# A change to a kernel

A Trainium2 kernel in Tile. Each change is traced through the code before it is run; then its result is given, and at the end why.

## The inputs

From the reference program:

~~~python
kernel_name = 'mk_adj_preln_d2_adj_512_5e125e'
~~~

The reference program's inputs, by name, type and shape:

~~~text
x: float32 [128, 128, 512]
adj: float32 [128, 128, 128]
L0_gnn_W1: float32 [1024, 512]
L0_gnn_b1: float32 [1024]
L0_gnn_gamma: float32 [1024]
L0_gnn_beta: float32 [1024]
L0_gnn_W2: float32 [512, 1024]
L0_gnn_b2: float32 [512]
L1_gnn_W: float32 [512, 1024]
~~~

## The kernel

This version passes the check below.

~~~python
from contextlib import ExitStack
import concourse.bass as bass
import concourse.tile as tile
from concourse import mybir
from concourse._compat import with_exitstack
FP = mybir.dt.float32
FR = mybir.dt.float32r
AF = mybir.ActivationFunctionType
ALU = mybir.AluOpType
AX = mybir.AxisListType
PSUM = bass.MemoryType.PSUM
DRAM = bass.MemoryType.DRAM
EPS_LN = 1e-5
EPS_DEG = 1e-6
TINY = 1.1754943508222875e-38
DOWN = 1.0 - 2.0**-13
ONE_UP = 1.0 + 2.0**-12
DOWN_12 = 2.0**-12
@with_exitstack
def gnn_kernel(
    ctx: ExitStack,
    tc: tile.TileContext,
    x: bass.AP,
    adj: bass.AP,
    w1t: bass.AP,
    b1: bass.AP,
    gamma: bass.AP,
    beta: bass.AP,
    w2t: bass.AP,
    b2: bass.AP,
    wt: bass.AP,
    out: bass.AP,
):
    nc = tc.nc
    N, C, D = x.shape
    DH = w1t.shape[1]
    P = 128
    B = 32
    Q = P // B
    KD, KH = D // P, DH // P
    assert C == P and D == 512 and DH == 2 * D
    ADD, SUB, MUL, MAX, AND = ALU.add, ALU.subtract, ALU.mult, ALU.max, ALU.bitwise_and
    copy = nc.scalar.activation
    HALVES = slice(0, 512), slice(512, 1024)
    const = ctx.enter_context(tc.tile_pool(name="const", bufs=1))
    left = ctx.enter_context(tc.tile_pool(name="left", bufs=1))
    pool = ctx.enter_context(tc.tile_pool(name="pool", bufs=1))
    dram = ctx.enter_context(tc.tile_pool(name="dram", bufs=3, space=DRAM))
    psum = ctx.enter_context(tc.tile_pool(name="psum", bufs=6, space=PSUM))
    def combine(eng, dst, a, b, op):
        width = 256 if eng is nc.gpsimd else dst.shape[1]
        for c in range(0, dst.shape[1], width):
            s = slice(c, c + width)
            eng.tensor_tensor(dst[:, s], a[:, s], b[:, s], op)
    FILL, FILL_DIFF = [], []
    def fill(columns, diff=False):
        (FILL_DIFF if diff else FILL).append(columns)
    def filled(t, todo):
        while todo:
            columns = todo.pop()
            while columns > 0:
                w = min(columns, 512)
                nc.tensor.matmul(t[:, :w], eps.to_broadcast([P, P]), eps.to_broadcast([P, w]),
                                 start=True, stop=True, skip_group_check=True)
                columns -= w
        return t
    def bank(name):
        return filled(psum.tile([P, 512], FP, tag="w", name=name), FILL)
    def small_bank(name):
        return filled(psum.tile([P, 512], FP, tag="n", name=name, bufs=2), FILL)
    done = set()
    def stage(f):
        def run(g, *a):
            key = f, g, *(v for v in a if type(v) is int)
            if 0 <= g < N and key not in done:
                done.add(key)
                f(g, *a)
        run.f = f
        return run
    SPARE = {}
    def place(p, shape, tag, name, g):
        at = SPARE_AT.get((g, name))
        if at is None:
            return p.tile(shape, FP, tag=tag, name=name)
        part, i = at
        if part not in SPARE:
            SPARE[part] = const.tile([P, 4, 512], FP, tag=part, name=part + "s")
        width = 1
        for v in shape[1:]:
            width *= v
        t = SPARE[part].rearrange("p k c -> p (k c)")[:, 512 * i : 512 * i + width]
        if len(shape) == 3:
            return t.rearrange("p (k c) -> p k c", c=shape[2])
        if len(shape) == 4:
            return t.rearrange("p (i k c) -> p i k c", i=shape[1], c=shape[3])
        return t
    D_, E_ = N - 2, N - 1
    SPARE_AT = {
        (E_, "nb"): ("w10d", 0), (E_, "nt"): ("w10d", 2),
        (E_, "nh"): ("w10h", 0), (E_, "nl"): ("w10h", 2), (E_, "nd"): ("w10l", 0), (D_, "hh"): ("w10l", 2), (D_, "hl"): ("w10l", 3),
        (D_, "hd"): ("w11h", 0), (E_, "hh"): ("w11h", 1), (E_, "hl"): ("w11h", 2), (E_, "hd"): ("w11h", 3),
        (D_, "bh"): ("w11l", 0), (D_, "bl"): ("w11l", 1), (D_, "bd"): ("w11l", 2),
        (E_, "g"): ("w11d", 0), (E_, "h3"): ("w11d", 1), (D_, "gb_t"): ("w11d", 2), (E_, "o"): ("w11d", 3),
    }
    b1_bc = const.tile([P, DH], FP, name="b1_bc")
    b2_bc = const.tile([P, D], FP, name="b2_bc")
    c0 = const.tile([P, D], FP, name="c0")
    gb = const.tile([P, 2, KH], FP, name="gb")
    eps = const.tile([P, 1], FP, name="eps")
    eps_root = const.tile([P, 1], FP, name="eps_root")
    nc.vector.memset(eps, EPS_LN)
    class Half:
        def __init__(self, name):
            self.name = name
            self.raw = const.tile([P, KD, 512], FP, tag=name + "d", name=name + "r")
            self.h, self.l = (const.tile([P, KD, 512], FP, tag=name + m, name=name + m).bitcast(FR)
                              for m in "hl")
            self.d = None
        def high(self, i):
            c = slice(2 * i, 2 * i + 2)
            copy(self.h[:, c], self.raw[:, c], AF.Copy, scale=DOWN / 4096.0)
        def low(self, i):
            c = slice(2 * i, 2 * i + 2)
            nc.vector.scalar_tensor_tensor(self.l[:, c], self.h[:, c], -4096.0, self.raw[:, c], MUL, ADD)
        def rest(self, i, eng=None):
            if self.d is None:
                self.d = const.tile([P, KD, 512], FP, tag=self.name + "d", name=self.name + "d").bitcast(FR)
            if eng:
                if eng is nc.gpsimd:
                    for k in (2 * i, 2 * i + 1):
                        combine(eng, self.d[:, k], self.l[:, k], self.h[:, k], SUB)
                    return
                c = slice(2 * i, 2 * i + 2)
                eng.tensor_tensor(self.d[:, c], self.l[:, c], self.h[:, c], SUB)
                return
            for k in (2 * i, 2 * i + 1):
                b = bank("wd")
                nc.tensor.matmul(b, UNIT[0], self.l[:, k], start=True, stop=False)
                nc.tensor.matmul(b, UNIT[1], self.h[:, k], start=False, stop=True)
                copy(self.d[:, k], b, AF.Copy)
    w1, w2, w3 = ([Half(f"w{n}{i}") for i in range(2)] for n in (1, 2, 3))
    UNIT = []
    def unit():
        t = pool.tile([P, 3, P], FP, tag="anp", name="unit").bitcast(FR)
        zero = pool.tile([P, P], FP, tag="ant", name="zero")
        nc.gpsimd.memset(zero, 0.0)
        for i, v in enumerate((1.0, -1.0)):
            nc.gpsimd.affine_select(out=t[:, i], in_=zero, compare_op=ALU.not_equal, fill=v, base=0,
                                    pattern=[[-1, P]], channel_multiplier=1)
            UNIT.append(t[:, i])
    def load_w1(half, i):
        src = w1t.rearrange("(k p) h -> p k h", p=P)
        c = slice(2 * i, 2 * i + 2)
        nc.sync.dma_start(out=w1[half].raw[:, c], in_=src[:, c, HALVES[half]])
    def load_w2(half):
        src = w2t.rearrange("(j k a) o -> j a k o", j=Q, a=B)
        for j in range(Q):
            nc.sync.dma_start(out=w2[half].raw[B * j : B * (j + 1)],
                              in_=src[j, :, KD * half : KD * (half + 1)])
    def load_w3(half):
        src = wt.rearrange("(n j k a) o -> n j a k o", n=2, j=Q, a=B)
        for j in range(Q):
            nc.sync.dma_start(out=w3[half].raw[B * j : B * (j + 1)], in_=src[1 - half, j])
    def scale_w2(k, eng):
        t = w2[k // KD].raw[:, k % KD]
        if eng is nc.scalar:
            copy(t, t, AF.Copy, scale=vector_of(1, k))
        else:
            eng.tensor_scalar(t, t, vector_of(1, k), None, MUL)
    def load_bias(dst, src):
        nc.sync.dma_start(out=dst, in_=src.partition_broadcast(P))
    def load_affine():
        for j in range(Q):
            for i, v in enumerate((beta, gamma)):
                nc.gpsimd.dma_start(
                    out=gb[B * j : B * (j + 1), i].rearrange("a (l m) -> a l m", m=2),
                    in_=v.rearrange("(l a) (j m) -> j a l m", a=B, j=Q)[j])
    def vector_of(i, k):
        c = 2 * (k % 4) + k // 4
        return gb[:, i, c : c + 1]
    BETA = []
    def beta_row(k):
        if not BETA:
            BETA.append(bank("pc"))
        nc.tensor.matmul(BETA[0], vector_of(0, k).to_broadcast([P, P]), w2[k // KD].raw[:, k % KD],
                         start=(k == 0), stop=(k == KH - 1))
    def beta_out():
        nc.vector.tensor_scalar(c0, BETA[0], DOWN_12, None, MUL)
    X, ADJ, ADJB, ANT = {}, {}, {}, {}
    def load_blocks(dst, src, queue=nc.sync):
        for j in range(Q):
            queue.dma_start(
                out=dst[B * j : B * (j + 1)].rearrange("b (i a) -> b i a", a=B),
                in_=src.rearrange("(i b) (j a) -> j b i a", b=B, a=B)[j],
            )
    @stage
    def load_x(g):
        X[g] = pool.tile([P, D], FP, tag="x", name="x_t", bufs=6)
        nc.sync.dma_start(out=X[g], in_=x[g])
    @stage
    def load_adj(g):
        ADJ[g] = pool.tile([P, P], FP, tag="adj", name="adj_t")
        nc.sync.dma_start(out=ADJ[g], in_=adj[g])
    @stage
    def load_adjb(g, queue=nc.sync):
        ADJB[g] = pool.tile([P, P], FP, tag="adjb", name="adjb", bufs=2)
        load_blocks(ADJB[g], adj[g], queue)
    STATS = {}
    def sums(key, src, junk, width, func=AF.Identity):
        STATS[key] = t = pool.tile([P, 8], FP, tag=f"st{key[0]}", name="st", bufs=2)
        copy(junk, src, func, accum_out=t[:, 0:1])
        copy(t[:, 1:2], t[:, 0:1], AF.Copy, scale=-1.0 / width)
    def spread(key, src, junk, width):
        t = STATS[key]
        copy(junk, src, AF.Square, bias=t[:, 1:2], accum_out=t[:, 2:3])
        copy(t[:, 3:4], t[:, 2:3], AF.Sqrt, bias=eps, scale=1.0 / width)
    @stage
    def scales(g, kind):
        t = STATS[kind, g]
        nc.vector.reciprocal(t[:, 4:5], t[:, 3:4])
        nc.vector.tensor_tensor(t[:, 5:6], t[:, 1:2], t[:, 4:5], MUL)
    def normalise(key, dst, src, func):
        t = STATS.pop(key)
        copy(dst, src, func, bias=t[:, 5:6], scale=t[:, 4:5])
    SB, HT, S, DN, H0, Z, PZ, SPLIT = ({} for _ in range(8))
    @stage
    def mean_operator(g):
        a = ADJ.pop(g)
        deg = pool.tile([P, 1], FP, tag="deg", name="deg", bufs=2)
        nc.vector.tensor_reduce(deg, a, AX.X, ADD)
        nc.vector.tensor_scalar(deg, deg, EPS_DEG, 1.0 / 4096.0, MAX, MUL)
        nc.vector.reciprocal(deg, deg)
        nc.vector.tensor_scalar(a, a, deg, None, MUL)
        ADJ[g] = a
    @stage
    def mean_out(g):
        ANT[g] = trip_out(ADJ.pop(g), "an")
    @stage
    def mean_in(g):
        d = ANT[g]
        ANT[g] = pool.tile([P, P], FP, tag="anb", name="anb")
        load_blocks(ANT[g], d)
    @stage
    def mean_transpose(g):
        anb = ANT[g]
        full = pool.tile([P, P], FP, tag="ant", name="ant")
        nc.vector.transpose(full, anb)
        parts = place(pool, [P, 3, P], "anp", "anp", g).bitcast(FR)
        ANT[g] = h, l, d = [parts[:, i] for i in range(3)]
        copy(h, full, AF.Copy, scale=DOWN / 4096.0)
        def rest():
            nc.vector.scalar_tensor_tensor(l, h, -4096.0, full, MUL, ADD)
            nc.vector.scalar_tensor_tensor(d, h, -4097.0, full, MUL, ADD)
        SPLIT["an", g] = rest
    @stage
    def mean_rest(g):
        SPLIT.pop(("an", g))()
    @stage
    def incidence(g):
        HT[g] = at = pool.tile([P, P], FP, tag="ht", name="adjt")
        nc.vector.transpose(at, ADJB.pop(g))
        SB[g] = sb = pool.tile([P, P + 1], FP, tag="sb", name="sb")
        nc.vector.tensor_scalar(sb[:, P : P + 1], at[:, 0:1], DOWN_12, None, MUL)
        cnt = pool.tile([P, 1], FP, tag="cnt", name="cnt", bufs=2)
        nc.vector.tensor_scalar(at, at, 0.0, None, ALU.not_equal, ADD, accum_out=cnt)
        nc.vector.tensor_scalar(cnt, cnt, 1.0, None, MAX)
        nc.vector.reciprocal(cnt, cnt)
        nc.vector.tensor_scalar(sb[:, :P], at, cnt, None, MUL)
    @stage
    def node_matrix(g):
        ps = small_bank("ps_s")
        nc.tensor.matmul(ps[:, : P + 1], HT.pop(g), SB.pop(g), start=True, stop=True)
        s = pool.tile([P, P + 1], FP, tag="s", name="s", bufs=4)
        copy(s, ps[:, : P + 1], AF.Copy)
        S[g] = s[:, :P]
        DN[g] = s[:, P : P + 1]
    @stage
    def node_scale(g):
        inv = pool.tile([P, 1], FP, tag="inv", name="inv", bufs=2)
        w = DN[g]
        nc.vector.tensor_scalar(inv, w, TINY, None, MAX)
        nc.vector.reciprocal(inv, inv)
        DN[g] = dn = pool.tile([P, 2], FP, tag="dinv", name="dinv", bufs=6)
        nc.vector.scalar_tensor_tensor(dn[:, 0:1], w, 0.0, inv, ALU.is_gt, MUL)
        nc.vector.tensor_scalar(dn[:, 1:2], dn[:, 0:1], ONE_UP, None, MUL)
    @stage
    def x_sums(g, tag="B"):
        H0[g] = pool.tile([P, D], FP, tag=tag, name="h0")
        sums((1, g), X[g], H0[g], D)
    @stage
    def x_spread(g):
        spread((1, g), X[g], H0[g], D)
    @stage
    def x_norm(g):
        normalise((1, g), H0[g], X[g], AF.Relu)
    @stage
    def residual(g, eng=nc.gpsimd):
        combine(eng, X[g], X[g], H0[g], ADD)
        combine(eng, X[g], X[g], b2_bc, ADD)
    @stage
    def conv1_nodes(g):
        PZ[g] = z = small_bank("pz")
        for k in range(KD):
            nc.tensor.matmul(z[:, k * P : (k + 1) * P], H0[g][:, k * P : (k + 1) * P], S[g],
                             start=True, stop=True)
    @stage
    def conv1_high(g, early=False):
        if early:
            z = [left.tile([P, KD, P], FP, tag=f"h{i}", name="z") for i in (1, 2, 3)]
        else:
            z = left.tile([P, 3, KD, P], FP, tag="z", name="z")
            z = [z[:, i] for i in range(3)]
        z = [v.bitcast(FR) for v in z]
        h, l, d = (v.rearrange("p k c -> p (k c)") for v in z)
        pz = PZ.pop(g)
        copy(h, pz, AF.Copy, scale=DOWN)
        Z[g] = [lambda k, v=v: v[:, k, :] for v in z]
        def low():
            nc.vector.tensor_tensor(l, pz, h, SUB)
        def rest():
            nc.vector.scalar_tensor_tensor(d, h, ONE_UP, pz, MUL, SUB)
        PZ[g] = low, rest
    @stage
    def conv1_low(g):
        PZ[g][0]()
    @stage
    def conv1_rest(g):
        PZ.pop(g)[1]()
    def product(left, halves, main, name):
        kk = KD * len(halves)
        def right(m, k):
            return getattr(halves[k // KD], "hld"[m])[:, k % KD, :]
        pm, pd = bank(name + "m"), bank(name + "d")
        for i in range(2):
            for k in range(kk):
                nc.tensor.matmul(pm, left[i](k), right(i, k), start=(i == 0 and k == 0),
                                 stop=(i == 1 and k == kk - 1))
        main(pm)
        filled(pd, FILL_DIFF)
        for k in range(kk):
            nc.tensor.matmul(pd, left[2](k), right(2, k), start=(k == 0),
                             stop=(k == kk - 1), skip_group_check=True)
        return pd
    R, PR, NT, N_LEFT, G, PG, PY, H3, H3T, H_LEFT, GB, PB, OP = ({} for _ in range(13))
    @stage
    def conv1_weights(g, half):
        PR[g, half] = product(Z[g], w1[half : half + 1], lambda pm: PY.update({(g, half): pm}), "r")
    @stage
    def conv1_main(g, half):
        if half == 0:
            R[g] = pool.tile([P, DH], FP, tag="r", name="r")
        copy(R[g][:, HALVES[half]], PY.pop((g, half)), AF.Copy, scale=DN[g][:, 1:2])
    @stage
    def conv1_out(g, half):
        r, dn = R[g][:, HALVES[half]], DN[g]
        nc.vector.scalar_tensor_tensor(r, PR.pop((g, half)), dn[:, 0:1], r, MUL, ADD)
    @stage
    def conv1_bias(g, half, eng=nc.gpsimd):
        r = R[g][:, HALVES[half]]
        combine(eng, r, r, b1_bc[:, HALVES[half]], ADD)
    @stage
    def inner_sums(g):
        sums((2, g), R[g], R[g], DH, AF.Relu)
    @stage
    def inner_spread(g):
        spread((2, g), R[g], pool.tile([P, DH], mybir.dt.bfloat16, tag="junk", name="junk"), DH)
    @stage
    def inner_norm(g):
        normalise((2, g), R[g], R[g], AF.Identity)
    def trip_out(src, name):
        d = dram.tile(list(src.shape), FP, tag=name + "d", name=name + "_scratch")
        nc.sync.dma_start(out=d, in_=src)
        return d
    def trip_in(d, tag, name, g):
        width = d.shape[1]
        t = place(left if tag == "t2" else pool, [P, Q, width // P, B], tag, name + "b", g)
        for j in range(Q):
            nc.sync.dma_start(out=t[B * j : B * (j + 1)].rearrange("b i k a -> b i (k a)"),
                              in_=d.rearrange("(i b) (j e) -> j b i e", b=B, j=Q)[j])
        return t
    def turned(t, tag, name, g):
        nt = place(left, [P, t.shape[2], P], tag, name + "t", g)
        nc.vector.transpose(nt.rearrange("p k (i b) -> p k i b", b=B),
                            t.rearrange("p i k a -> p k i a"))
        return nt
    @stage
    def inner_out(g):
        NT[g] = trip_out(R.pop(g), "n")
    @stage
    def inner_in(g):
        NT[g] = trip_in(NT[g], "t2", "n", g)
    def split_high(key, a, tags):
        h, l, d = ([list(a.shape), tag, key[0] + m] for tag, m in zip(tags, "hld"))
        def part(shape, tag, name):
            return place(left, shape, tag, name, key[1]).bitcast(FR)
        h = part(*h)
        copy(h, a, AF.Copy, scale=DOWN)
        def low(eng=nc.gpsimd):
            SPLIT[key] = part(*l)
            combine(eng, *(v.rearrange("p k c -> p (k c)") if len(v.shape) > 2 else v for v in (SPLIT[key], a, h)), SUB)
        def rest():
            low = SPLIT.pop(key)
            t = part(*d)
            nc.vector.scalar_tensor_tensor(t, h, 2.0**-12, low, MUL, SUB)
            return [lambda k, v=v: v[:, k] for v in (h, low, t)] if len(a.shape) > 2 else (h, low, t)
        return low, rest
    @stage
    def inner_turn(g):
        NT[g] = turned(NT[g], "t1", "n", g)
    @stage
    def inner_high(g):
        NT[g] = split_high(("n", g), NT[g], ("t3", "t2", "t1"))
    @stage
    def inner_low(g, *eng):
        NT[g][0](*eng)
    @stage
    def inner_rest(g):
        N_LEFT[g] = NT.pop(g)[1]()
    def turned_now(key, src, tags, stages):
        done.update((v.f, key[1]) for v in stages)
        k = src.shape[1] // P
        h, l = (place(left, [P, k, P], tag, key[0] + m, key[1]).bitcast(FR) for tag, m in zip(tags, "hl"))
        for i in range(0, k, 4):
            b = bank("pt")
            for n in range(4):
                nc.tensor.transpose(b[:, n * P : (n + 1) * P], src[:, (i + n) * P : (i + n + 1) * P], TURN[0])
            t = b.rearrange("p (n c) -> p n c", n=4)
            copy(h[:, i : i + 4], t, AF.Copy, scale=DOWN)
            nc.vector.tensor_tensor(l[:, i : i + 4], t, h[:, i : i + 4], SUB)
        def rest():
            d = place(left, [P, k, P], tags[2], key[0] + "d", key[1]).bitcast(FR)
            nc.vector.scalar_tensor_tensor(d, h, 2.0**-12, l, MUL, SUB)
            return [lambda n, v=v: v[:, n] for v in (h, l, d)]
        return None, rest
    TURN = []
    def turn_unit():
        t = pool.tile([P, P], FP, tag="ht", name="unit")
        nc.gpsimd.memset(t, 0.0)
        nc.gpsimd.affine_select(out=t, in_=t, compare_op=ALU.not_equal, fill=1.0, base=0,
                                pattern=[[-1, P]], channel_multiplier=1)
        TURN[:] = [t]
    def layer1_norm_now(g):
        done.add((layer1_norm.f, g))
        t = STATS.pop((3, g))
        copy(H3[g].rearrange("c (k j a) -> c j k a", j=Q, a=B), X[g].rearrange("c (j k a) -> c j k a", j=Q, a=B),
             AF.Relu, bias=t[:, 5:6], scale=t[:, 4:5])
    def layer1_now(g):
        H3T[g] = turned_now(("h", g), H3.pop(g), ("h2", "h3", "h1"),
                            (layer1_trip_out, layer1_trip_in, layer1_turn, layer1_high, layer1_low))
    @stage
    def conv2_weights(g):
        PG[g] = product(N_LEFT.pop(g), w2, lambda pm: PY.update({g: pm}), "g")
    @stage
    def conv2_main(g):
        G[g] = t = place(pool, [P, D], "A", "g", g)
        copy(t, PY.pop(g), AF.Copy, scale=ONE_UP)
    @stage
    def conv2_weights_out(g):
        nc.vector.tensor_tensor(G[g], PG.pop(g), G[g], ADD)
    @stage
    def conv2_bias(g, eng=nc.gpsimd):
        combine(eng, G[g], G[g], c0, ADD)
    @stage
    def conv2_nodes(g):
        PY[g] = py = small_bank("py")
        nc.tensor.matmul(py, S.pop(g), G.pop(g), start=True, stop=True)
    @stage
    def conv2_out(g):
        nc.vector.scalar_tensor_tensor(X[g], PY.pop(g), DN.pop(g)[:, 0:1], X[g], MUL, ADD)
    @stage
    def layer1_sums(g):
        H3[g] = place(pool, [P, D], "A", "h3", g)
        sums((3, g), X[g], H3[g], D)
    @stage
    def layer1_spread(g):
        spread((3, g), X[g], H3[g], D)
    @stage
    def layer1_norm(g):
        normalise((3, g), H3[g], X[g], AF.Relu)
    @stage
    def layer1_trip_out(g):
        H3T[g] = trip_out(H3.pop(g), "h")
    @stage
    def layer1_trip_in(g):
        H3T[g] = trip_in(H3T[g], "hbt", "h", g)
    @stage
    def layer1_turn(g):
        H3T[g] = turned(H3T[g], "h1", "h", g)
    @stage
    def layer1_high(g):
        H3T[g] = split_high(("h", g), H3T[g], ("h2", "h3", "h1"))
    @stage
    def layer1_low(g, *eng):
        H3T[g][0](*eng)
    @stage
    def layer1_rest(g):
        H_LEFT[g] = H3T.pop(g)[1]()
    @stage
    def layer1_mean(g):
        PB[g] = product(H_LEFT[g], w3[:1], lambda pm: PY.update({("b", g): pm}), "b")
    @stage
    def layer1_mean_main(g):
        GB[g] = t = place(pool, [P, D], "hbt", "gb_t", g)
        copy(t, PY.pop(("b", g)), AF.Copy, scale=ONE_UP)
    @stage
    def layer1_mean_out(g):
        nc.vector.tensor_tensor(GB[g], PB.pop(g), GB[g], ADD)
    @stage
    def layer1_mean_high(g):
        GB[g] = split_high(("b", g), GB[g], ("h2", "h3", "h1"))
    @stage
    def layer1_mean_low(g, *eng):
        GB[g][0](*eng)
    @stage
    def layer1_mean_rest(g):
        GB[g] = GB[g][1]()
    @stage
    def layer1_self(g):
        OP[g] = product(H_LEFT.pop(g), w3[1:], lambda pm: PY.update({("o", g): pm}), "a")
    @stage
    def layer1_self_main(g):
        o = place(pool, [P, D], "junk", "o", g)
        copy(o, PY.pop(("o", g)), AF.Copy, scale=4096.0 * ONE_UP)
        OP[g] = o, OP[g]
    @stage
    def aggregate(g):
        for i, (left, right) in enumerate(zip(ANT.pop(g), GB.pop(g))):
            nc.tensor.matmul(OP[g] if i == 2 else PY["o", g], left, right, start=False, stop=i > 0,
                             skip_group_check=True)
    @stage
    def layer1_self_out(g):
        o, pd = OP[g]
        nc.vector.scalar_tensor_tensor(o, pd, 4096.0, o, MUL, ADD)
    @stage
    def finish(g):
        o = OP.pop(g)[0]
        nc.vector.scalar_tensor_tensor(o, o, 0.0, X.pop(g), MAX, ADD)
        nc.sync.dma_start(out=out[g], in_=o)
    def step(s):
        layer1_self_main(s - 4)
        conv2_bias(s - 2)
        layer1_high(s - 3)
        x_norm(s + 1)
        node_matrix(s + 1)
        conv2_nodes(s - 2)
        layer1_self_out(s - 4)
        mean_out(s - 3)
        inner_out(s - 1)
        inner_in(s - 1)
        finish(s - 4)
        layer1_low(s - 3)
        load_x(s + 2)
        mean_in(s - 3)
        load_adjb(s + 3)
        conv1_main(s, 0)
        conv2_out(s - 2)
        conv1_nodes(s + 1)
        conv1_weights(s, 1)
        load_adj(s - 2)
        layer1_sums(s - 2)
        layer1_spread(s - 2)
        layer1_rest(s - 3)
        conv1_out(s, 0)
        conv1_main(s, 1)
        layer1_mean(s - 3)
        inner_turn(s - 1)
        scales(s - 2, 3)
        layer1_self(s - 3)
        conv1_high(s + 1)
        conv1_out(s, 1)
        residual(s + 1)
        inner_high(s - 1)
        layer1_norm(s - 2)
        layer1_mean_main(s - 3)
        conv1_low(s + 1)
        conv1_bias(s, 0)
        mean_transpose(s - 3)
        conv1_bias(s, 1)
        inner_low(s - 1)
        layer1_mean_out(s - 3)
        layer1_trip_out(s - 2)
        inner_sums(s)
        layer1_mean_high(s - 3)
        conv1_rest(s + 1)
        mean_operator(s - 2)
        node_scale(s + 1)
        inner_spread(s)
        scales(s, 2)
        inner_rest(s - 1)
        conv2_weights(s - 1)
        layer1_mean_low(s - 3)
        mean_rest(s - 3)
        layer1_mean_rest(s - 3)
        incidence(s + 2)
        aggregate(s - 3)
        conv1_weights(s + 1, 0)
        x_sums(s + 2)
        inner_norm(s)
        x_spread(s + 2)
        conv2_main(s - 1)
        layer1_trip_in(s - 2)
        conv2_weights_out(s - 1)
        layer1_turn(s - 2)
        scales(s + 2, 1)
    def head():
        copy(eps_root, eps, AF.Sqrt)
        load_x(0)
        load_adjb(2)
        load_w1(0, 0)
        load_w1(0, 1)
        load_w1(1, 0)
        load_w1(1, 1)
        load_affine()
        unit()
        load_adjb(0, nc.scalar)
        load_adjb(1)
        load_x(1)
        x_sums(0)
        load_adj(0)
        x_spread(0)
        scales(0, 1)
        load_w2(0)
        load_w2(1)
        load_bias(b2_bc, b2)
        x_norm(0)
        w1[0].high(0)
        w1[0].high(1)
        load_x(2)
        incidence(0)
        w1[0].low(0)
        fill(2944)
        node_matrix(0)
        conv1_nodes(0)
        w1[0].low(1)
        w1[1].high(0)
        conv1_high(0)
        w1[1].high(1)
        w1[0].rest(0, nc.vector)
        load_bias(b1_bc, b1)
        conv1_low(0)
        conv1_rest(0)
        x_sums(1, "A")
        x_spread(1)
        node_scale(0)
        w1[0].rest(1, nc.vector)
        scales(1, 1)
        w1[1].low(1)
        fill(512)
        x_norm(1)
        incidence(1)
        w1[1].low(0)
        conv1_weights(0, 0)
        conv1_main(0, 0)
        beta_row(0)
        scale_w2(0, nc.scalar)
        node_matrix(1)
        beta_row(1)
        scale_w2(1, nc.scalar)
        w1[1].rest(0, nc.vector)
        w1[1].rest(1, nc.vector)
        w2[0].high(0)
        conv1_nodes(1)
        conv1_high(1, True)
        conv1_weights(0, 1)
        conv1_low(1)
        conv1_rest(1)
        beta_row(2)
        beta_row(3)
        conv1_main(0, 1)
        conv1_out(0, 0)
        scale_w2(2, nc.vector)
        load_adjb(3)
        scale_w2(3, nc.vector)
        conv1_weights(1, 0)
        conv1_bias(0, 0, nc.vector)
        w2[0].high(1)
        conv1_out(0, 1)
        conv1_bias(0, 1, nc.vector)
        beta_row(4)
        load_w3(1)
        load_w3(0)
        beta_row(5)
        beta_row(6)
        node_scale(1)
        residual(0)
        beta_row(7)
        inner_sums(0)
        conv1_weights(1, 1)
        w2[0].low(1)
        inner_spread(0)
        scale_w2(5, nc.vector)
        scale_w2(4, nc.vector)
        scales(0, 2)
        scale_w2(6, nc.vector)
        x_sums(2)
        scale_w2(7, nc.vector)
        w2[0].low(0)
        incidence(2)
        fill(256)
        inner_norm(0)
        inner_out(0)
        x_spread(2)
        scales(2, 1)
        w2[1].high(0)
        w2[1].low(0)
        node_matrix(2)
        x_norm(2)
        node_scale(2)
        w2[1].high(1)
        load_adjb(4)
        fill(384)
        conv1_nodes(2)
        conv1_main(1, 0)
        conv1_main(1, 1)
        conv1_high(2)
        w2[0].rest(1)
        conv1_low(2)
        conv1_rest(2)
        beta_out()
        inner_in(0)
        inner_turn(0)
        residual(1)
        conv1_out(1, 0)
        w3[0].high(0)
        fill(512)
        load_x(3)
        conv1_out(1, 1)
        w2[1].low(1)
        load_x(4)
        conv1_bias(1, 0, nc.vector)
        inner_high(0)
        conv1_weights(2, 0)
        conv1_bias(1, 1, nc.vector)
        conv1_weights(2, 1)
        inner_low(0, nc.vector)
        w2[0].rest(0)
        inner_sums(1)
        inner_spread(1)
        x_sums(3)
        w2[1].rest(0, nc.vector)
        scales(1, 2)
        inner_norm(1)
        inner_out(1)
        inner_rest(0)
        load_adjb(5)
        w3[0].high(1)
        w2[1].rest(1, nc.vector)
        incidence(3)
        conv2_weights(0)
        x_spread(3)
        fill(256)
        node_matrix(3)
        scales(3, 1)
        x_norm(3)
        residual(2)
        node_scale(3)
        conv2_main(0)
        conv1_main(2, 0)
        conv2_weights_out(0)
        conv1_nodes(3)
        conv2_bias(0, nc.vector)
        fill(384)
        conv2_nodes(0)
        conv1_high(3, True)
        fill(384)
        conv1_low(3)
        conv1_rest(3)
        conv2_out(0)
        conv1_weights(3, 0)
        conv1_main(2, 1)
        conv1_out(2, 0)
        conv1_bias(2, 0, nc.vector)
        layer1_sums(0)
        layer1_spread(0)
        inner_in(1)
        inner_turn(1)
        conv1_out(2, 1)
        inner_high(1)
        scales(0, 3)
        inner_low(1, nc.vector)
        inner_rest(1)
        layer1_norm(0)
        w3[1].high(0)
        conv2_weights(1)
        layer1_trip_out(0)
        mean_operator(0)
        conv1_bias(2, 1, nc.vector)
        inner_sums(2)
        inner_spread(2)
        w3[0].low(1)
        scales(2, 2)
        conv2_main(1)
        inner_norm(2)
        conv2_weights_out(1)
        conv2_bias(1, nc.vector)
        inner_out(2)
        mean_out(0)
        w3[1].low(0)
        fill(1024)
        conv2_nodes(1)
        w3[0].low(0)
        conv1_weights(3, 1)
        layer1_trip_in(0)
        w3[1].high(1)
        mean_in(0)
        residual(3)
        load_adj(1)
        x_sums(4)
        x_spread(4)
        scales(4, 1)
        x_norm(4)
        incidence(4)
        conv2_out(1)
        layer1_turn(0)
        w3[1].low(1)
        layer1_high(0)
        fill(384)
        node_matrix(4)
        node_scale(4)
        inner_in(2)
        w3[0].rest(0, nc.vector)
        layer1_low(0, nc.vector)
        w3[0].rest(1)
        layer1_rest(0)
        w3[1].rest(0)
        w3[1].rest(1)
        load_adjb(6)
        load_x(5)
        mean_transpose(0)
    def tail():
        a, b, c, d, e = range(N - 5, N)
        layer1_self_main(a)
        inner_out(d)
        turn_unit()
        layer1_high(b)
        conv2_bias(c, nc.vector)
        conv2_nodes(c)
        mean_out(b)
        inner_in(d)
        layer1_self_out(a)
        layer1_low(b, nc.vector)
        conv1_main(e, 0)
        finish(a)
        conv1_weights(e, 1)
        conv2_out(c)
        layer1_sums(c)
        layer1_spread(c)
        load_adj(c)
        layer1_rest(b)
        inner_turn(d)
        conv1_out(e, 0)
        conv1_main(e, 1)
        inner_high(d)
        layer1_mean(b)
        scales(c, 3)
        layer1_self(b)
        conv1_out(e, 1)
        mean_in(b)
        conv1_bias(e, 0, nc.vector)
        layer1_mean_main(b)
        mean_transpose(b)
        layer1_norm(c)
        conv1_bias(e, 1, nc.vector)
        inner_low(d, nc.vector)
        layer1_mean_out(b)
        mean_operator(c)
        inner_sums(e)
        layer1_mean_high(b)
        inner_spread(e)
        layer1_mean_low(b, nc.vector)
        scales(e, 2)
        inner_rest(d)
        inner_norm(e)
        conv2_weights(d)
        mean_rest(b)
        layer1_trip_out(c)
        layer1_mean_rest(b)
        conv2_main(d)
        aggregate(b)
        layer1_trip_in(c)
        conv2_weights_out(d)
        layer1_self_main(b)
        layer1_turn(c)
        layer1_high(c)
        fill(512)
        conv2_bias(d, nc.vector)
        inner_out(e)
        conv2_nodes(d)
        layer1_self_out(b)
        mean_out(c)
        inner_in(e)
        mean_in(c)
        layer1_low(c, nc.vector)
        conv2_out(d)
        load_adj(d)
        layer1_rest(c)
        layer1_sums(d)
        layer1_spread(d)
        layer1_mean(c)
        inner_turn(e)
        finish(b)
        scales(d, 3)
        inner_high(e)
        layer1_self(c)
        layer1_norm(d)
        mean_transpose(c)
        layer1_mean_main(c)
        layer1_trip_out(d)
        layer1_mean_out(c)
        mean_operator(d)
        layer1_mean_high(c)
        inner_low(e)
        inner_rest(e)
        mean_rest(c)
        layer1_mean_low(c, nc.vector)
        conv2_weights(e)
        layer1_mean_rest(c)
        conv2_main(e)
        mean_out(d)
        conv2_weights_out(e)
        layer1_trip_in(d)
        aggregate(c)
        layer1_turn(d)
        layer1_self_main(c)
        layer1_high(d)
        conv2_bias(e)
        fill(640)
        layer1_low(d)
        conv2_nodes(e)
        layer1_self_out(c)
        mean_in(d)
        conv2_out(e)
        layer1_rest(d)
        load_adj(e)
        layer1_mean(d)
        layer1_sums(e)
        finish(c)
        layer1_spread(e)
        layer1_mean_main(d)
        layer1_self(d)
        scales(e, 3)
        mean_transpose(d)
        layer1_mean_out(d)
        layer1_mean_high(d)
        mean_rest(d)
        layer1_norm_now(e)
        layer1_mean_low(d, nc.vector)
        layer1_mean_rest(d)
        aggregate(d)
        mean_operator(e)
        layer1_self_main(d)
        mean_out(e)
        mean_in(e)
        layer1_now(e)
        layer1_self_out(d)
        fill(1408)
        layer1_rest(e)
        layer1_mean(e)
        finish(d)
        layer1_mean_main(e)
        layer1_mean_out(e)
        mean_transpose(e)
        layer1_self(e)
        mean_rest(e)
        layer1_mean_high(e)
        layer1_mean_low(e, nc.vector)
        layer1_mean_rest(e)
        aggregate(e)
        layer1_self_main(e)
        layer1_self_out(e)
        finish(e)
    with tc.manual_schedule():
        head()
        for s in range(-4, N - 1):
            step(s)
        tail()
_OUT = ((128, 128, 512), "float32")
def kernel(x, adj, L0_gnn_W1, L0_gnn_b1, L0_gnn_gamma, L0_gnn_beta, L0_gnn_W2, L0_gnn_b2, L1_gnn_W):
    import numpy as np
    import concourse.bacc as bacc
    from concourse.bass_utils import run_bass_kernel_spmd
    given = {
        "x": np.asarray(x),
        "adj": np.asarray(adj),
        "w1t": np.asarray(L0_gnn_W1).T,
        "b1": np.asarray(L0_gnn_b1),
        "gamma": np.asarray(L0_gnn_gamma).reshape(-1, 128).T,
        "beta": np.asarray(L0_gnn_beta).reshape(-1, 128).T,
        "w2t": np.asarray(L0_gnn_W2).T,
        "b2": np.asarray(L0_gnn_b2),
        "wt": np.asarray(L1_gnn_W).T,
    }
    nc = bacc.Bacc("TRN2", target_bir_lowering=False, num_devices=1)
    arrays, args = {}, []
    for name, a in given.items():
        a = np.ascontiguousarray(a)
        arrays[f"in_{name}_dram"] = a
        args.append(nc.dram_tensor(f"in_{name}_dram", a.shape, mybir.dt.from_np(a.dtype), kind="ExternalInput").ap())
    shape, dtype = _OUT
    args.append(nc.dram_tensor("out_dram", shape, mybir.dt.from_np(np.dtype(dtype)), kind="ExternalOutput").ap())
    with tile.TileContext(nc) as tc:
        gnn_kernel(tc, *args)
    r = run_bass_kernel_spmd(nc, [arrays], core_ids=[0])
    return r.results[0]["out_dram"]
~~~

## The check

Each version is built for the chip and then run in the instruction-level simulator with its race detector on. The run must end, and the outputs must be finite and agree with the reference within bounds. A version can fail by a data race, a semaphore race, a deadlock, NaN or inf, wrong values, a read of memory that it has not written, or a refusal by the build. The simulator fills memory that was never written with NaN and refuses most reads of bytes that still belong to an earlier tile. Tile gives a tile its slot at its first write; tiles of one tag take their slots in the order in which the code first writes them, while other ready work may be reordered; a deadlock over slots is found when the kernel is built.

## Change 1, to the kernel above

~~~diff
--- before.py
+++ after.py
@@ -96,6 +96,7 @@
         return t
     D_, E_ = N - 2, N - 1
     SPARE_AT = {
+        (1, "r"): ("w30h", 0), (2, "r"): ("w30l", 0), (3, "r"): ("w31h", 0),
         (E_, "nb"): ("w10d", 0), (E_, "nt"): ("w10d", 2),
         (E_, "nh"): ("w10h", 0), (E_, "nl"): ("w10h", 2), (E_, "nd"): ("w10l", 0), (D_, "hh"): ("w10l", 2), (D_, "hl"): ("w10l", 3),
         (D_, "hd"): ("w11h", 0), (E_, "hh"): ("w11h", 1), (E_, "hl"): ("w11h", 2), (E_, "hd"): ("w11h", 3),
@@ -113,18 +114,20 @@
         def __init__(self, name):
             self.name = name
             self.raw = const.tile([P, KD, 512], FP, tag=name + "d", name=name + "r")
-            self.h, self.l = (const.tile([P, KD, 512], FP, tag=name + m, name=name + m).bitcast(FR)
-                              for m in "hl")
-            self.d = None
+            self.h = self.l = self.d = None
+        def part(self, m):
+            if getattr(self, m) is None:
+                t = const.tile([P, KD, 512], FP, tag=self.name + m, name=self.name + m).bitcast(FR)
+                setattr(self, m, t)
+            return getattr(self, m)
         def high(self, i):
             c = slice(2 * i, 2 * i + 2)
-            copy(self.h[:, c], self.raw[:, c], AF.Copy, scale=DOWN / 4096.0)
+            copy(self.part("h")[:, c], self.raw[:, c], AF.Copy, scale=DOWN / 4096.0)
         def low(self, i):
             c = slice(2 * i, 2 * i + 2)
-            nc.vector.scalar_tensor_tensor(self.l[:, c], self.h[:, c], -4096.0, self.raw[:, c], MUL, ADD)
+            nc.vector.scalar_tensor_tensor(self.part("l")[:, c], self.h[:, c], -4096.0, self.raw[:, c], MUL, ADD)
         def rest(self, i, eng=None):
-            if self.d is None:
-                self.d = const.tile([P, KD, 512], FP, tag=self.name + "d", name=self.name + "d").bitcast(FR)
+            self.part("d")
             if eng:
                 if eng is nc.gpsimd:
                     for k in (2 * i, 2 * i + 1):
@@ -348,7 +351,7 @@
     @stage
     def conv1_main(g, half):
         if half == 0:
-            R[g] = pool.tile([P, DH], FP, tag="r", name="r")
+            R[g] = place(pool, [P, DH], "r", "r", g)
         copy(R[g][:, HALVES[half]], PY.pop((g, half)), AF.Copy, scale=DN[g][:, 1:2])
     @stage
     def conv1_out(g, half):
@@ -828,7 +831,130 @@
         load_x(5)
         mean_transpose(0)
     def tail():
-        a, b, c, d, e = range(N - 5, N)
+        y, z, a, b, c, d, e = range(N - 7, N)
+        layer1_self_main(y)
+        conv2_bias(a)
+        layer1_high(z)
+        x_norm(d)
+        node_matrix(d)
+        conv2_nodes(a)
+        layer1_self_out(y)
+        mean_out(z)
+        inner_out(b)
+        inner_in(b)
+        finish(y)
+        layer1_low(z)
+        load_x(e)
+        mean_in(z)
+        conv1_main(c, 0)
+        conv2_out(a)
+        conv1_nodes(d)
+        conv1_weights(c, 1)
+        load_adj(a)
+        layer1_sums(a)
+        layer1_spread(a)
+        layer1_rest(z)
+        conv1_out(c, 0)
+        conv1_main(c, 1)
+        layer1_mean(z)
+        inner_turn(b)
+        scales(a, 3)
+        layer1_self(z)
+        conv1_high(d)
+        conv1_out(c, 1)
+        residual(d)
+        inner_high(b)
+        layer1_norm(a)
+        layer1_mean_main(z)
+        conv1_low(d)
+        conv1_bias(c, 0)
+        mean_transpose(z)
+        conv1_bias(c, 1)
+        inner_low(b)
+        layer1_mean_out(z)
+        layer1_trip_out(a)
+        inner_sums(c)
+        layer1_mean_high(z)
+        conv1_rest(d)
+        mean_operator(a)
+        node_scale(d)
+        inner_spread(c)
+        scales(c, 2)
+        inner_rest(b)
+        conv2_weights(b)
+        layer1_mean_low(z)
+        mean_rest(z)
+        layer1_mean_rest(z)
+        incidence(e)
+        aggregate(z)
+        conv1_weights(d, 0)
+        x_sums(e)
+        inner_norm(c)
+        x_spread(e)
+        conv2_main(b)
+        layer1_trip_in(a)
+        conv2_weights_out(b)
+        layer1_turn(a)
+        scales(e, 1)
+        layer1_self_main(z)
+        conv2_bias(b)
+        layer1_high(a)
+        x_norm(e)
+        node_matrix(e)
+        conv2_nodes(b)
+        layer1_self_out(z)
+        mean_out(a)
+        inner_out(c)
+        inner_in(c)
+        finish(z)
+        layer1_low(a)
+        mean_in(a)
+        conv1_main(d, 0)
+        conv2_out(b)
+        conv1_nodes(e)
+        conv1_weights(d, 1)
+        load_adj(b)
+        layer1_sums(b)
+        layer1_spread(b)
+        layer1_rest(a)
+        conv1_out(d, 0)
+        conv1_main(d, 1)
+        layer1_mean(a)
+        inner_turn(c)
+        scales(b, 3)
+        layer1_self(a)
+        conv1_high(e)
+        conv1_out(d, 1)
+        residual(e)
+        inner_high(c)
+        layer1_norm(b)
+        layer1_mean_main(a)
+        conv1_low(e)
+        conv1_bias(d, 0)
+        mean_transpose(a)
+        conv1_bias(d, 1)
+        inner_low(c)
+        layer1_mean_out(a)
+        layer1_trip_out(b)
+        inner_sums(d)
+        layer1_mean_high(a)
+        conv1_rest(e)
+        mean_operator(b)
+        node_scale(e)
+        inner_spread(d)
+        scales(d, 2)
+        inner_rest(c)
+        conv2_weights(c)
+        layer1_mean_low(a)
+        mean_rest(a)
+        layer1_mean_rest(a)
+        aggregate(a)
+        conv1_weights(e, 0)
+        inner_norm(d)
+        conv2_main(c)
+        layer1_trip_in(b)
+        conv2_weights_out(c)
+        layer1_turn(b)
         layer1_self_main(a)
         inner_out(d)
         turn_unit()
@@ -971,7 +1097,7 @@
         finish(e)
     with tc.manual_schedule():
         head()
-        for s in range(-4, N - 1):
+        for s in range(3, N - 3):
             step(s)
         tail()
 _OUT = ((128, 128, 512), "float32")
~~~

### Trace

1. The diff, hunk by hunk.
   - `SPARE_AT` gains `(1, "r"): ("w30h", 0)`, `(2, "r"): ("w30l", 0)` and `(3, "r"): ("w31h", 0)`. These are tags of the one-buffer pool `const`.
   - `Half.__init__` no longer makes the `h` and `l` tiles. `part(m)` makes `h`, `l` or `d` at first use, under tag `name + m`.
   - `high`, `low` and `rest` go through `part`.
   - `conv1_main` takes `R[g]` from `place(pool, [P, DH], "r", "r", g)`.
   - `tail` gets the bodies of two steps written out, with `y, z, a, b, c, d, e`.
   - The loop becomes `range(3, N - 3)`. `head` has no hunk: the line offsets between the third and fourth hunks (348 to 351, 828 to 831) agree with nothing changed between them.

2. Does the loop change lose work? `_OUT` gives N = 128. The old trips were s = -4..126; the new ones are 3..124, and the tail spells out 125 and 126.
   - For s = 2 the stages with a graph in range are `conv2_bias(0)`, `x_norm(3)`, `node_matrix(3)`, `inner_out(1)`, `load_x(4)`, `load_adjb(5)`, `conv1_main(2, 0/1)`, `conv1_weights(3, 0)`, `inner_norm(2)`, `mean_operator(0)`, `incidence(4)`, `conv2_main(1)`, `layer1_turn(0)`, `scales(4, 1)` and their neighbours. Each has a call in `head`, so `done` made it a no-op.
   - Earlier trips touch smaller graph numbers and are equally empty. Dropping -4..2 changes nothing.

3. Do the spelled-out steps match s = 125 and 126? With N = 128, y..e = 121..127.
   - For s = 125, `s - 4` = 121 = y, `s - 2` = 123 = a, `s + 1` = 126 = d and `s + 2` = 127 = e. `load_adjb(s + 3)` asks for graph 128, which is out of range and is left out.
   - For s = 126, `s + 2` = 128, so `load_x`, `incidence`, `x_sums`, `x_spread` and `scales(.., 1)` drop out. The text has `x_norm(e)` and `conv1_weights(e, 0)` in their places.
   - The old tail begins at `layer1_self_main(a)`, as before. This part is equivalent.

4. Names and shapes of `part`. `high` creates `h` before `low` reads `self.h`; `low` creates `l` before `rest` reads `self.l`. In `head` every `high(i)` stands before its `low(i)`, and both `low` calls of a half stand before its first `rest`. `part("d")` gives the same second tile under tag `...d` that the removed `if self.d is None` gave. Nothing is read before it is written on this account.

5. Shape of the placed `R`. `place` makes `SPARE["w30h"]` as `[P, 4, 512]`, flattens it to 2048 columns and returns columns 0..1023 for `[P, 1024]`. `HALVES` cut this at 512. The weight tile has the same shape, so the slot stays at 8 KiB per partition and space does not grow.

6. Now the tags. `const` has `bufs=1`, so `SPARE["w30h"]` and the weight tile made by `w3[0].part("h")` share one slot. The later of the two can have its first write only after every access of the earlier one has ended. Which comes first, and does the earlier one end in time? Each of the three graphs needs its own look.

7. Graph 1, tag `w30h`. In `head`, `conv1_main(1, 0)` writes the spare first. It is then read and written by `conv1_main(1, 1)`, `conv1_out(1, 0)`, `conv1_out(1, 1)`, `conv1_bias(1, 0/1)`, `inner_sums(1)`, `inner_spread(1)` and `inner_norm(1)`, and last read by the DMA of `inner_out(1)`.
   - `w3[0].high(0)` stands directly after `conv1_out(1, 0)`, well before `inner_sums(1)`. It is an `activation` on ScalarE whose first write needs the spare released.
   - The release needs `inner_out(1)`, which needs `inner_norm(1)`, also an `activation` on ScalarE and written later. The Trainium skill's PSUM page states that ScalarE queues are strict FIFO.
   - Kept in the written order under `tc.manual_schedule()`, ScalarE stops at `high(0)` and never reaches the sums that would free the slot. If the builder could move `high(0)` back, this one could resolve; the printed lines do not show what `manual_schedule` allows. The finding is left conditional.

8. Graph 2, tag `w30l`. The spare is first written by `conv1_main(2, 0)` and last read by `inner_out(2)`.
   - `w3[0].low(1)` on VectorE makes the weight tile and stands between `inner_spread(2)` and `scales(2, 2)`.
   - `scales(2, 2)` is VectorE work that feeds `inner_norm(2)` and so `inner_out(2)`. In written order VectorE blocks on `low(1)` ahead of the reciprocal that the release needs. This is the same kind of cycle, again depending on order.

9. Graph 3, tag `w31h`. Where is `conv1_main(3, 0)`? `head` contains `conv1_weights(3, 0)` and `conv1_weights(3, 1)` but no `conv1_main(3, ...)`. The first call is in `step(3)`, `conv1_main(s, 0)`. So the weight tile `w31h` comes first: `w3[1].high(0)` in `head` writes it, and `SPARE["w31h"]` comes second.
   - The spare's first write must wait until the weight tile has had its last access.
   - That tile is read by `product(H_LEFT.pop(g), w3[1:], ...)` in `layer1_self(g)` for every g from 0 to 127.

10. Could reordering rescue graph 3? `layer1_self(3)` reads `H_LEFT[3]`, which comes from `X[3]` after `conv2_out(3)`. That comes through `conv2_weights(3)` and `N_LEFT[3]`, made from `NT[3]`, which `inner_out(3)` writes from `R[3]`. So the last reads of `w31h` include one that needs `R[3]`, while the first write of `R[3]` needs those reads finished. The cycle runs through data alone and no issue order breaks it.

11. Would it instead overwrite the weights and give wrong numbers? That would need two tiles of a `bufs=1` tag alive in one slot. The slot is given at first write and only after the earlier tile's accesses end, so the build meets an unsatisfiable wait before any value is computed.

12. The existing spares, for contrast. `(E_, "nb")` on `w10d` is first written at `inner_in(e)`, after `conv1_weights(e, 1)`, the last reader of `w1`. The old entries take slots whose weights are finished; the new `w31h` entry takes one whose weights are live until the end.

13. Weighing. The tail rewrite, the loop bounds and the lazy creation are sound. Tags `w30h` and `w30l` each form a slot cycle in the written order, and `w30h` is met first. Tag `w31h` forms a cycle through data on every order. The forecast is a deadlock over slots, found when the kernel is built.

Verdict before the run: it deadlocks (chance of passing: 3 in 100).

### Result

The version deadlocked.

~~~text
DeadlockException: Deadlock detected!
Tile w30h_428 (needed by I-429, InstActivation from kernel.py::125) is waiting for a slot of tag 'w30h' (without tag= or offset=, a tile's tag is its name) of pool 'const' (bufs=1); all of that tag's slots are held by w30hs_399.
If the tiles on a line above must be live at the same time, raise bufs= for their tag or give some of them another tag.
  line 1127, in kernel: with tile.TileContext(nc) as tc:
~~~

## Trying a fix

Steps 7 to 9 found this. The message shows step 7's cycle: weight tile `w30h_428`, needed by the activation I-429, waits on the one slot of `const` held by spare `w30hs_399`, graph 1's `R`. Steps 8 and 9 name the same slip for `w30l` and `w31h`.

~~~diff
--- before.py
+++ after.py
@@ -97,5 +97,5 @@
     D_, E_ = N - 2, N - 1
     SPARE_AT = {
-        (1, "r"): ("w30h", 0), (2, "r"): ("w30l", 0), (3, "r"): ("w31h", 0),
+        (1, "r"): ("w30l", 0), (2, "r"): ("w31l", 0),
         (E_, "nb"): ("w10d", 0), (E_, "nt"): ("w10d", 2),
         (E_, "nh"): ("w10h", 0), (E_, "nl"): ("w10h", 2), (E_, "nd"): ("w10l", 0), (D_, "hh"): ("w10l", 2), (D_, "hl"): ("w10l", 3),
~~~

`R[1]` in `w30l` ends at `inner_out(1)`, before `w3[0].low(1)`; `R[2]` in `w31l` ends at `inner_out(2)`, before `w3[1].low(0)`. Graph 3 starts after all `w3` parts are written, so its `R` returns to tag `r`, free since `inner_out(0)`. Tile sizes and tag counts do not grow. The remaining risk is a fault in the lazy creation or written-out steps that the deadlock hid; the trace found none, so passing is likely. Chance of passing: 91 in 100.

The patched version passed the check.

The pass confirms the new homes: `w30l` for `R[1]`, `w31l` for `R[2]`, tag `"r"` for `R[3]`. It cures the fault without moving an instruction in the text and gives up the third spare entry; it was not run on a chip. "Graph 3 starts after all `w3` parts are written" is false: `conv1_weights(3, 0)` stands before `w3[1].high(0)`; only `R[3]` starts later.

## Why change 1 failed

The deciding rule comes from the check's text: a tile gets its slot at its first write, and with `bufs=1` the slot must be released before the next tile of the tag is written. Under `tc.manual_schedule()` ScalarE was kept in the written order, so work behind the blocked activation cannot free it. Before change 1, `R` came from `pool` tag `"r"`, and the `w3` high and low tags held only weights.

On a chip. The build stops while the instructions are being ordered, so no program exists and nothing reaches a chip.

The trace in hindsight. The forecast was right, and by the reported cause. Step 7 decided it: it named the tag, the holder from `conv1_main(1, 0)` and the blocked `high(0)`.

Step 7 left open what `manual_schedule` allows. The result shows that the builder did not move `high(0)` behind the release.

Step 8's `w30l` cycle and step 10's `w31h` cycle were not reached by the run. The patched version has neither: `w30l` now holds `R[1]`, finished before `w3[0].low(1)`, and the `(3, "r")` entry is gone. Step 10 holds by the code: the last `layer1_self` calls read that weight tile, while `layer1_self(3)` needs `R[3]`.

The patched version keeps the lazy `part`, the written-out tail and the new loop bounds, and passes with them together; no run tested one of them alone.

To carry over. When a temporary is lent a one-buffer tag that a weight also uses, list the first write and last access of both tiles in issue order. Nothing that the first tile's release needs may depend on the second tile's first write, either through data or by standing behind it on an engine kept in the written order.
